# Re-spaced layer-norm tail of the closing windows: normalise split across two windows on the scalar engine, Newton and statistics steps spread over four chunks on the vector engine

A Trainium2 kernel in raw Bass, reviewed for correctness before it was run.

## The reference

~~~python
import numpy as np
import jax
import jax.numpy as jnp
def _softmax(x, axis=-1):
    return jax.nn.softmax(x, axis=axis)
def _gelu(x):
    return jax.nn.gelu(x, approximate=True)
def _silu(x):
    return jax.nn.silu(x)
def _sigmoid(x):
    return jax.nn.sigmoid(x)
def _layernorm(x, axis=-1, eps=1e-05):
    m = jnp.mean(x, axis=axis, keepdims=True)
    v = jnp.var(x, axis=axis, keepdims=True)
    return (x - m) / jnp.sqrt(v + eps)
def _scatter_add(tgt, idx, src, axis=0):
    return tgt.at[idx].add(src)
def _segment_sum(src, seg, n):
    return jax.ops.segment_sum(src, seg, n)
kernel_name = 'mk_adj_resnorm_d1_adj_r2_3fdbcf'
def setup_inputs(seed: int=0):
    np.random.seed(seed)
    _w = jnp.asarray
    def _rec_inputs():
        import jax
        import jax.numpy as jnp
        _gk = jax.random.key(seed)
        x = -0.000929 + 1 * jax.random.normal(jax.random.fold_in(_gk, 1), (8192, 128), jnp.float32)
        _a = jax.random.bernoulli(jax.random.fold_in(_gk, 2), 0.000976562, (8192, 8192))
        _a = jnp.logical_or(_a, jnp.eye(8192, dtype=bool))
        _af = _a.astype(jnp.float32)
        _af = _af * jax.random.uniform(jax.random.fold_in(_gk, 3), (8192, 8192), jnp.float32, 0.05, 1)
        adj = _af
        return (x, adj)
    x, adj = _rec_inputs()
    def _L0_gnn_setup():
        import jax, jax.numpy as jnp
        import numpy as np
        N = 4096
        D = 128
        key = jax.random.key(seed)
        kx, ka, kw1, kw2 = jax.random.split(key, 4)
        x = jax.random.normal(kx, (N, D), dtype=jnp.float32)
        A = jax.random.uniform(ka, (N, N), dtype=jnp.float32)
        s = 0.05
        W1 = jax.random.normal(kw1, (D, D), dtype=jnp.float32) * s
        b1 = jnp.zeros((D,), dtype=jnp.float32)
        W2 = jax.random.normal(kw2, (D, D), dtype=jnp.float32) * s
        b2 = jnp.zeros((D,), dtype=jnp.float32)
        return {'x': x, 'A': A, 'W1': W1, 'b1': b1, 'W2': W2, 'b2': b2}
    _L0_gnn_all = _L0_gnn_setup()
    _L0_gnn_in = {k: v for k, v in _L0_gnn_all.items() if k in ('W1', 'b1', 'W2', 'b2')}
    del _L0_gnn_all
    return {'x': x, 'adj': adj, 'L0_gnn_W1': _L0_gnn_in['W1'], 'L0_gnn_b1': _L0_gnn_in['b1'], 'L0_gnn_W2': _L0_gnn_in['W2'], 'L0_gnn_b2': _L0_gnn_in['b2']}
def reference(x, adj, L0_gnn_W1, L0_gnn_b1, L0_gnn_W2, L0_gnn_b2):
    import jax
    import jax.numpy as jnp
    def _L0_gnn_ref(x, A, W1, b1, W2, b2):
        import jax, jax.numpy as jnp
        import numpy as np
        N = 4096
        D = 128
        h = jax.nn.relu(jnp.matmul(A, jnp.matmul(x, W1)) + b1)
        h = jax.nn.relu(jnp.matmul(A, jnp.matmul(h, W2)) + b2)
        return h
    x = _layernorm(x + _L0_gnn_ref(x, adj, L0_gnn_W1, L0_gnn_b1, L0_gnn_W2, L0_gnn_b2), axis=-1)
    return x
_drawn_inputs = setup_inputs
def setup_inputs(seed=0):
    import zlib
    import numpy as np
    out = dict(_drawn_inputs(seed))
    spreads = {'L0_gnn_b1': (0.0, 0.1), 'L0_gnn_b2': (0.0, 0.1)}
    factors = {}
    for name, (base, spread) in spreads.items():
        noise = np.random.default_rng([zlib.crc32(name.encode()), seed]).standard_normal(out[name].shape)
        drawn = base * np.exp(spread * noise) if base else spread * noise
        out[name] = jnp.asarray(drawn.astype(out[name].dtype))
    for name, factor in factors.items():
        out[name] = (out[name] * factor).astype(out[name].dtype)
    return out
~~~

## The kernel before

This version passed the check below.

~~~python
from contextlib import ExitStack
import concourse.bass as bass
from concourse import mybir
ALU = mybir.AluOpType
ACT = mybir.ActivationFunctionType
F32 = mybir.dt.float32
F32R = mybir.dt.float32r
P = 128
D = 128
BLOCK = 512
TILES = BLOCK // P
HALF = 2
CHUNKS = TILES // HALF
RING = 4
GROUP = 2
LAGS = 6
ALIGN = 32
EARLY = 4
EPS = 1e-5
LAYER1, FUSED, AGAIN = "layer1", "fused", "again"
def row_plan(phase, blocks):
    known = GROUP * phase
    own, ahead = list(range(known, known + GROUP)), list(range(known + GROUP, blocks))
    single = [(LAYER1, None, kb) for kb in (ahead[:-1] + own + ahead[-1:] if phase else own + ahead)]
    again = [(AGAIN, q, kb) for q in range(phase) for kb in range(known - GROUP, known)]
    fused = [(FUSED, None, kb) for kb in range(known)]
    begin = single[:-2][:2]
    light = begin + again + single[len(begin):-2]
    paired = len(light) - (EARLY if GROUP * (phase + 1) == blocks else 0)
    plan, used = [], 0
    for n, block in enumerate(light):
        plan.append(block)
        while used < min(len(fused), len(fused) * (n + 1) // paired):
            plan.append(fused[used])
            used += 1
    return plan + single[-2:]
def kept_column(j, c, blocks):
    return blocks - 2 * HALF * (c + 1) + j * HALF
def columns_kept(phase, blocks):
    return sum(GROUP * (phase + 1) <= kept_column(0, c, blocks) for c in range(GROUP))
class Row:
    def __init__(self, phase, blocks):
        self.phase, self.start = phase, GROUP * phase
        self.chunks = [(kind, q, kb, half) for kind, q, kb in row_plan(phase, blocks) for half in range(CHUNKS)]
        self.first, self.last = {}, {}
        for n, (kind, q, _, _) in enumerate(self.chunks):
            sums = {LAYER1: ["one"], FUSED: ["one", "two"], AGAIN: [q]}[kind]
            for s in sums:
                self.first.setdefault(s, n)
                self.last[s] = n
        self.leaving = sorted((s for s in self.last if s != "one"), key=lambda s: self.last[s])
        assert all(self.last[s] + RING < len(self.chunks) for s in self.leaving)
        assert len(self.chunks) % RING == 0
        self.last_of_column = {kb: n for n, (kind, _, kb, _) in enumerate(self.chunks) if kind == FUSED}
        self.keeps = {n: kb - self.start for n, (kind, _, kb, _) in enumerate(self.chunks)
                      if kind == LAYER1 and kb - self.start < columns_kept(phase, blocks)}
        self.rereads = {n: kb - self.start + GROUP for n, (kind, q, kb, _) in enumerate(self.chunks)
                        if kind == AGAIN and q == phase - 1
                        and kb - self.start + GROUP < columns_kept(phase - 1, blocks)}
        loaded = [n for n in range(len(self.chunks)) if n not in self.rereads]
        self.loads = [sum(m % RING == s for m in loaded) for s in range(RING)]
        self.loads_before = {n: sum(m % RING == n % RING for m in loaded if m < n) for n in loaded}
        self.load_after = {}
        for n in loaded:
            after = [m for m in loaded if m < n and m % RING == n % RING] or [n - RING]
            if n in self.keeps:
                after += [m for m, c in self.rereads.items() if c == self.keeps[n]
                          and self.chunks[m][3] == self.chunks[n][3]]
                assert max(after) < n
            self.load_after[n] = max(after)
    def leaving_before(self, n):
        return [s for s in self.leaving if self.last[s] + RING == n]
    def row_of(self, q, r):
        return r + (GROUP * q - self.start)
def gnn_kernel(nc, a_t, x_t, w1, b1, w2, b2, ident, out):
    blocks = x_t.shape[1] // BLOCK
    phases = blocks // GROUP
    rows = [Row(p, blocks) for p in range(phases)]
    per_row = [len(r.chunks) for r in rows]
    in_dram = blocks * CHUNKS
    begins = [GROUP * sum(per_row[:p]) for p in range(phases + 1)]
    leaves = [GROUP * sum(len(r.leaving) for r in rows[:p]) for p in range(phases + 1)]
    loads_begin = [[GROUP * sum(r.loads[s] for r in rows[:p]) for s in range(RING)] for p in range(phases + 1)]
    early = range(2 * GROUP, blocks - GROUP, 2)
    closing = [(kb, half) for kb in range(blocks - GROUP, blocks) for half in range(CHUNKS)]
    assert len(closing) == RING and blocks % 2 == 0 and GROUP == HALF == 2 and BLOCK == HALF * CHUNKS * P
    with ExitStack() as ctx:
        def sb(name, shape, dt=F32):
            return ctx.enter_context(nc.sbuf_tensor(name, shape, dt))
        def psum(name, shape):
            return ctx.enter_context(nc.psum_tensor(name, shape, F32))
        def sem(name):
            return ctx.enter_context(nc.semaphore(name))
        base_of_y = -(-nc.sbuf_base // ALIGN) * ALIGN
        y_hi = sb("y_hi", [P, blocks, BLOCK], F32R)
        y_lo = sb("y_lo", [P, blocks, BLOCK], F32R)
        z_hi = sb("z_hi", [P, blocks, BLOCK], F32R)
        z_lo = sb("z_lo", [P, blocks, BLOCK], F32R)
        size = blocks * BLOCK * mybir.dt.size(F32)
        y_place = [nc.alloc_sbuf_tensor_at(f"y_place{h}", [P, blocks, BLOCK], F32, offset=base_of_y + h * size)
                   for h in range(CHUNKS)]
        z_place = [nc.alloc_sbuf_tensor_at(f"z_place{h}", [P, blocks, BLOCK], F32, offset=base_of_y + (2 + h) * size)
                   for h in range(CHUNKS)]
        a_raw = sb("a_raw", [P, RING, HALF, BLOCK])
        a_hi = sb("a_hi", [P, RING, HALF, BLOCK], F32R)
        a_lo = sb("a_lo", [P, RING, HALF, BLOCK], F32R)
        side = sb("side", [P, blocks, BLOCK])
        row_t = sb("row_t", [P, 2, BLOCK])
        x_again = sb("x_again", [P, 2, BLOCK])
        result = sb("result", [P, 2, BLOCK])
        w1_sb = sb("w1_sb", [P, D])
        w2_sb = sb("w2_sb", [P, D])
        id_sb = sb("id_sb", [P, P])
        bias = sb("bias", [P, 2])
        stats = sb("stats", [P, TILES, 6])
        mean_var = sb("mean_var", [P, TILES, 2])
        eps = sb("eps", [P, 1])
        deviation = sb("deviation", [P, TILES])
        guess = sb("guess", [P, TILES])
        newton = sb("newton", [P, TILES])
        inverse = sb("inverse", [P, TILES])
        shift = sb("shift", [P, TILES])
        one = psum("one", [P, 2, BLOCK])
        two = psum("two", [P, BLOCK])
        again = psum("again", [P, 2, BLOCK])
        small = psum("small", [P, 2, BLOCK])
        w1_in, weights_in, eps_set = sem("w1_in"), sem("weights_in"), sem("eps_set")
        x_in = [sem(f"x_in{g}") for g in range(blocks)]
        a_in = [sem(f"a_in{s}") for s in range(RING)]
        early_in = sem("early_in")
        kept_waits = sem("kept_waits")
        a_hi_made = sem("a_hi_made")
        a_lo_made = sem("a_lo_made")
        a_used = sem("a_used")
        y_summed, y_hi_made, y_lo_made = sem("y_summed"), sem("y_hi_made"), sem("y_lo_made")
        h1_made = sem("h1_made")
        z_summed, z_hi_made, z_lo_made = sem("z_summed"), sem("z_hi_made"), sem("z_lo_made")
        two_left = sem("two_left")
        h2_summed, h2_made = sem("h2_summed"), sem("h2_made")
        x_again_in = [sem(f"x_again_in{s}") for s in range(2)]
        residual_made, turned, measured = sem("residual_made"), sem("turned"), sem("measured")
        variance_made, rooted, inverted = sem("variance_made"), sem("rooted"), sem("inverted")
        shift_made, result_made = sem("shift_made"), sem("result_made")
        stored = [sem(f"stored{s}") for s in range(2)]
        def turns(eng, turn):
            for p, row in enumerate(rows):
                if p in (0, phases - 1):
                    for j in range(GROUP):
                        turn(row, j * per_row[p] + begins[p], j + row.start, p > 0 or j > 0)
                    continue
                with eng.Fori(0, GROUP) as j:
                    turn(row, j * per_row[p] + begins[p], j + row.start, True)
        def windows(eng, window):
            def at(w):
                window(w, w % 2, lambda lag: 0 <= w - lag < blocks)
            for w in range(LAGS):
                at(w)
            with eng.Fori(LAGS // 2, blocks // 2 - 1) as i:
                for parity in range(2):
                    window(i * 2 + parity, parity, lambda lag: True)
            for w in range(blocks - 2, blocks + LAGS):
                at(w)
        def closing_base(w):
            return w * len(closing) + begins[phases]
        def kept(j, c, half):
            return z_place[half][:, bass.ds(kept_column(j, c, blocks), HALF), :]
        def from_y(column, half):
            return y_place[half][:, bass.ds(column, HALF), :]
        def raw(n, row, r):
            _, _, kb, half = row.chunks[n]
            if n in row.keeps or n in row.rereads:
                return kept(r - row.start, row.keeps.get(n, row.rereads.get(n)), half)
            if row.phase == phases - 1 and r == blocks - 1 and kb >= blocks - GROUP:
                return from_y((kb - (blocks - GROUP)) * HALF, half)
            return a_raw[:, n % RING, :, :]
        def is_early(parity, w, n):
            kb = closing[n][0]
            return parity == 0 and kb == blocks - GROUP and (w in early if isinstance(w, int) else True)
        def is_last(w):
            return isinstance(w, int) and w == blocks - 1
        def windows_with(n, w, parity):
            if n >= CHUNKS:
                return w
            if isinstance(w, int):
                return w - sum(e < w for e in early)
            return (w - parity) // 2 + early[0] // 2
        def raw_closing(n, w, parity):
            kb, half = closing[n]
            if is_last(w):
                return from_y((kb - (blocks - GROUP)) * HALF, half)
            return from_y(w, half) if is_early(parity, w, n) else a_raw[:, n % RING, :, :]
        block = ctx.enter_context(nc.Block())
        @block.sync
        def _(sp):
            def load(n, place, chunk, after=None):
                if after is not None:
                    sp.wait_ge(a_lo_made, after)
                sp.dma_start(place, a_t[chunk, :, :, :]).then_inc(a_in[n % RING], 16)
            def load_x(kb):
                sp.dma_start(side[:, kb, :], x_t[:, kb * BLOCK:(kb + 1) * BLOCK]).then_inc(x_in[kb], 16)
            def turn(row, base, r, later):
                if not later:
                    sp.dma_start(w1_sb[:, :], w1).then_inc(w1_in, 16)
                    load_x(0)
                    load_x(1)
                last = row.phase == phases - 1 and r == blocks - 1
                for n, (kind, q, kb, half) in enumerate(row.chunks):
                    of = row.row_of(q, r) if kind == AGAIN else r
                    for w in early:
                        if last and n == min(row.last_of_column[w + 1] + 2 * RING, len(row.chunks) - 1):
                            sp.wait_ge(a_used, base + row.last_of_column[w + 1] + 1)
                            for h in range(CHUNKS):
                                sp.dma_start(from_y(w, h), a_t[w * in_dram + CHUNKS * (blocks - GROUP) + h, :, :, :])\
                                    .then_inc(early_in, 16)
                    if last and kind == LAYER1 and half == 0:
                        column = (kb - (blocks - GROUP)) * HALF + 1
                        sp.wait_ge(a_used, base + row.last_of_column[column] + 1)
                    if n not in row.rereads:
                        load(n, raw(n, row, r), of * in_dram + (CHUNKS * kb + half),
                             None if not later and n < RING else base + (row.load_after[n] + 1))
                    if not later and n == 0:
                        sp.dma_start(w2_sb[:, :], w2).then_inc(weights_in, 16)
                        sp.dma_start(bias[:, 0:1], b1).then_inc(weights_in, 16)
                        sp.dma_start(bias[:, 1:2], b2).then_inc(weights_in, 16)
                        sp.dma_start(id_sb[:, :], ident).then_inc(weights_in, 16)
                    if not later and half == 0 and kb + 2 < blocks:
                        load_x(kb + 2)
            turns(sp, turn)
            def window(w, parity, has):
                for n, (kb, half) in enumerate(closing):
                    if has(0) and not is_last(w) and not is_early(parity, w, n):
                        skipped = parity == 1 and n < CHUNKS and (not isinstance(w, int) or w - 1 in early)
                        load(n, a_raw[:, n % RING, :, :], w * in_dram + (CHUNKS * kb + half),
                             None if skipped else closing_base(w) + (n - RING + 1))
                    if n == 3 and has(5):
                        sp.wait_ge(result_made, w - 4)
                        sp.dma_start(out[w - 5, :, :], result[:, 1 - parity, :]).then_inc(stored[1 - parity], 16)
                    if n == 3 and has(2):
                        if has(4):
                            sp.wait_ge(residual_made, w - 3)
                        sp.dma_start(x_again[:, parity, :], x_t[:, bass.ds((w - 2) * BLOCK, BLOCK)])\
                            .then_inc(x_again_in[parity], 16)
            windows(sp, window)
            for parity in range(2):
                sp.wait_ge(stored[parity], 16 * (blocks // 2))
        @block.scalar
        def _(act):
            def round_chunk(n, base, place, loads, in_register=False, first=False):
                if loads is not None:
                    act.wait_ge(a_in[n % RING], loads)
                if not first:
                    act.wait_ge(a_used, base + (n - RING + 1))
                if in_register:
                    act.sem_inc(kept_waits, 1)
                nc.scalar.copy(a_hi[:, n % RING, :, :], place).then_inc(a_hi_made, 1)
            def round_y(kb):
                act.wait_ge(y_summed, kb + 1)
                nc.scalar.copy(y_hi[:, kb, :], small[:, kb % 2, :]).then_inc(y_hi_made, 1)
            def round_z(r):
                act.wait_ge(z_summed, r + 1)
                nc.scalar.copy(z_hi[:, bass.ds(r, 1), :], small[:, 0:1, :]).then_inc(z_hi_made, 1)
            def relu_h2(r):
                act.wait_ge(h2_summed, r + 1)
                h2_t = side[:, bass.ds(r, 1), :]
                nc.scalar.activation(h2_t, h2_t, ACT.Relu, bias=bias[:, 1:2]).then_inc(h2_made, 1)
            nc.scalar.preload_act_table(ACT.Sqrt)
            def turn(row, base, r, later):
                for n in range(len(row.chunks)):
                    if later and n == 6:
                        round_z(r - 1)
                    if not later and n < 2:
                        round_y(n)
                    if not later and n >= 5 and n % 2 == 1:
                        round_y(n // 2)
                    loads = None
                    if n not in row.rereads:
                        before = (r - row.start) * row.loads[n % RING] + loads_begin[row.phase][n % RING]
                        loads = before * 16 + 16 * (row.loads_before[n] + 1)
                    round_chunk(n, base, raw(n, row, r), loads, n in row.keeps and not isinstance(r, int),
                                not later and n < RING)
            turns(act, turn)
            def window(w, parity, has):
                for n in range(len(closing)):
                    if n == 0 and has(1) and not has(2):
                        round_z(blocks - 1)
                    if n == 1 and has(0) and has(2) or n == 0 and not has(0) and has(1):
                        relu_h2(w - 2)
                    if n == 2 and has(4):
                        act.wait_ge(shift_made, w - 3)
                        if has(6):
                            act.wait_ge(stored[parity], w * 8 - (32 + 8 * parity))
                    if n >= 2 and has(4):
                        for t in range(TILES // 2 * (n - 2), TILES // 2 * (n - 1)):
                            cols = slice(t * D, (t + 1) * D)
                            scaled = nc.scalar.activation(result[:, parity, cols], one[:, parity, cols], ACT.Identity,
                                                          scale=inverse[:, t:t + 1], bias=shift[:, t:t + 1])
                        if n == 3:
                            scaled.then_inc(result_made, 1)
                    if n == 3 and not has(0) and has(1):
                        relu_h2(w - 1)
                    if n == 3 and has(3):
                        if not has(4):
                            act.wait_ge(eps_set, 1)
                        act.wait_ge(variance_made, w - 2)
                        nc.scalar.activation(deviation[:, :], mean_var[:, :, 1], ACT.Sqrt, bias=eps[:, 0:1])\
                            .then_inc(rooted, 1)
                    if has(0):
                        if is_last(w):
                            loads = None
                        elif is_early(parity, w, n):
                            loads = None
                            if isinstance(w, int) and w == early[0]:
                                act.wait_ge(early_in, 16 * CHUNKS * len(early))
                        else:
                            loads = (windows_with(n, w, parity) + (loads_begin[phases][n] + 1)) * 16
                        round_chunk(n, closing_base(w), raw_closing(n, w, parity), loads)
            windows(act, window)
        @block.vector
        def _(dve):
            def rest_of_chunk(n, base, place):
                dve.wait_ge(a_hi_made, base + (n + 1))
                nc.vector.tensor_tensor(a_lo[:, n % RING, :, :], place, a_hi[:, n % RING, :, :],
                                        ALU.subtract).then_inc(a_lo_made, 1)
            def rest_of_y(kb):
                dve.wait_ge(y_hi_made, kb + 1)
                nc.vector.tensor_tensor(y_lo[:, kb, :], small[:, kb % 2, :], y_hi[:, kb, :],
                                        ALU.subtract).then_inc(y_lo_made, 1)
            def rest_of_z(r):
                dve.wait_ge(z_hi_made, r + 1)
                nc.vector.tensor_tensor(z_lo[:, bass.ds(r, 1), :], small[:, 0:1, :], z_hi[:, bass.ds(r, 1), :],
                                        ALU.subtract).then_inc(z_lo_made, 1)
            def make_h1(r, chunks, parity):
                dve.wait_ge(weights_in, 64)
                dve.wait_ge(a_used, chunks)
                nc.vector.tensor_scalar(row_t[:, 0, :], one[:, parity, :], bias[:, 0:1], 0.0, ALU.add, ALU.max)\
                    .then_inc(h1_made, 1)
            def take_out(s, row, base, r):
                dve.wait_ge(a_used, base + (row.last[s] + 1))
                of = r if s == "two" else row.row_of(s, r)
                total = side[:, bass.ds(of, 1), :]
                part = two[:, None, :] if s == "two" else again[:, s % 2:s % 2 + 1, :]
                if s == "two" or row.phase == 1:
                    nc.vector.tensor_copy(total, part).then_inc(two_left, 1)
                else:
                    nc.vector.tensor_tensor(total, part, total, ALU.add).then_inc(two_left, 1)
            nc.vector.memset(eps[:, :], EPS).then_inc(eps_set, 1)
            dve.wait_ge(eps_set, 1)
            nc.vector.memset(shift[:, :], 0.0).then_inc(two_left, 1)
            def turn(row, base, r, later):
                for n in range(len(row.chunks)):
                    if later and n == 3:
                        make_h1(r - 1, base, bass.ds((r - 1) % 2, 1))
                    if later and n == 6:
                        rest_of_z(r - 1)
                    if not later and n < 2:
                        rest_of_y(n)
                    if not later and n >= 5 and n % 2 == 1:
                        rest_of_y(n // 2)
                    for s in row.leaving_before(n):
                        take_out(s, row, base, r)
                    rest_of_chunk(n, base, raw(n, row, r))
            turns(dve, turn)
            def window(w, parity, has):
                for n in range(len(closing)):
                    if n == 3 and has(0) and not has(1):
                        make_h1(blocks - 1, begins[phases], slice((blocks - 1) % 2, (blocks - 1) % 2 + 1))
                    if n == 0 and has(1) and not has(2):
                        rest_of_z(blocks - 1)
                    if n == 0 and has(4):
                        dve.wait_ge(rooted, w - 3)
                        if has(5):
                            dve.wait_ge(result_made, w - 4)
                        nc.vector.reciprocal(guess[:, :], deviation[:, :]).then_inc(inverted, 1)
                        dve.wait_ge(inverted, w * 4 - 15)
                        nc.vector.scalar_tensor_tensor(out=newton[:, :], in0=mean_var[:, :, 1], scalar=EPS,
                                                       in1=guess[:, :], op0=ALU.add, op1=ALU.mult)\
                            .then_inc(inverted, 1)
                        dve.wait_ge(inverted, w * 4 - 14)
                        nc.vector.scalar_tensor_tensor(out=newton[:, :], in0=newton[:, :], scalar=-0.5,
                                                       in1=guess[:, :], op0=ALU.mult, op1=ALU.mult)\
                            .then_inc(inverted, 1)
                        dve.wait_ge(inverted, w * 4 - 13)
                        nc.vector.scalar_tensor_tensor(out=inverse[:, :], in0=newton[:, :], scalar=1.5,
                                                       in1=guess[:, :], op0=ALU.add, op1=ALU.mult)\
                            .then_inc(inverted, 1)
                        dve.wait_ge(inverted, w * 4 - 12)
                        nc.vector.scalar_tensor_tensor(out=shift[:, :], in0=mean_var[:, :, 0], scalar=-1.0,
                                                       in1=inverse[:, :], op0=ALU.mult, op1=ALU.mult)\
                            .then_inc(shift_made, 1)
                    if n == 1 and has(3):
                        dve.wait_ge(turned, w - 2)
                        for t in range(TILES):
                            last = nc.vector.bn_stats(stats[:, t, :], one[:, 1 - parity, t * D:(t + 1) * D])
                        last.then_inc(measured, 1)
                        dve.wait_ge(measured, w - 2)
                    if n == (3 if has(0) else 0) and has(1):
                        dve.wait_ge(a_used, closing_base(w))
                        total = side[:, bass.ds(w - 1, 1), :]
                        nc.vector.tensor_tensor(total, again[:, 1 - parity:2 - parity, :], total, ALU.add)\
                            .then_inc(h2_summed, 1)
                    if has(0):
                        rest_of_chunk(n, closing_base(w), raw_closing(n, w, parity))
                    if n == 1 and has(3):
                        for t in range(TILES):
                            last = nc.vector.bn_aggr(mean_var[:, t, :], stats[:, t, :])
                        last.then_inc(variance_made, 1)
            windows(dve, window)
        @block.gpsimd
        def _(pool):
            pool.wait_ge(z_summed, blocks)
            pool.wait_ge(weights_in, 64)
            def add_x(r, parity, first=False):
                if not first:
                    pool.wait_ge(turned, r - 1)
                pool.wait_ge(h2_made, r + 1)
                pool.wait_ge(x_again_in[parity], r * 8 + (16 - 8 * parity))
                nc.gpsimd.tensor_tensor(row_t[:, parity:parity + 1, :], side[:, bass.ds(r, 1), :],
                                        x_again[:, parity:parity + 1, :], ALU.add).then_inc(residual_made, 1)
            add_x(0, 0, True)
            add_x(1, 1, True)
            with pool.Fori(1, blocks // 2) as i:
                for parity in range(2):
                    add_x(i * 2 + parity, parity)
        @block.tensor
        def _(pe):
            def sum_chunk(n, base, targets, half, kb):
                slot = n % RING
                pe.wait_ge(a_lo_made, base + (n + 1))
                for t in range(HALF):
                    k = (HALF * half + t) * P
                    for total, hi, lo, begins_here, ends_here in targets:
                        nc.tensor.matmul(total, lo[:, kb, k:k + P], a_hi[:, slot, t, :],
                                         start=begins_here and t == 0, stop=False)
                        nc.tensor.matmul(total, hi[:, kb, k:k + P], a_hi[:, slot, t, :], start=False, stop=False)
                        last = nc.tensor.matmul(total, hi[:, kb, k:k + P], a_lo[:, slot, t, :], start=False,
                                                stop=ends_here and t == HALF - 1)
                last.then_inc(a_used, 1)
            def sum_y(kb):
                pe.wait_ge(x_in[kb], 16)
                for t in range(TILES):
                    last = nc.tensor.matmul(small[:, kb % 2, t * D:(t + 1) * D], side[:, kb, t * P:(t + 1) * P],
                                            w1_sb[:, :], start=True, stop=True)
                last.then_inc(y_summed, 1)
            def sum_z(r):
                pe.wait_ge(weights_in, 64)
                pe.wait_ge(h1_made, r + 1)
                for t in range(TILES):
                    last = nc.tensor.matmul(small[:, 0, t * D:(t + 1) * D], row_t[:, 0, t * P:(t + 1) * P],
                                            w2_sb[:, :], start=True, stop=True)
                last.then_inc(z_summed, 1)
            def turn(row, base, r, later):
                if not later:
                    pe.wait_ge(w1_in, 16)
                    sum_y(0)
                    sum_y(1)
                left = (r - row.start) * len(row.leaving) + (leaves[row.phase] + 1)
                parity = r % 2 if row.phase == 0 else pe.snap(r % 2)
                for n, (kind, q, kb, half) in enumerate(row.chunks):
                    targets = []
                    if kind in (LAYER1, FUSED):
                        if not later and half == 0:
                            pe.wait_ge(y_lo_made, kb + 1)
                        targets.append((one[:, bass.ds(parity, 1), :], y_hi, y_lo,
                                        n == row.first["one"], n == row.last["one"]))
                    if kind == FUSED:
                        if n == row.first["two"]:
                            pe.wait_ge(two_left, left)
                        targets.append((two[:, :], z_hi, z_lo, n == row.first["two"], n == row.last["two"]))
                    if kind == AGAIN:
                        if n == row.first[q]:
                            pe.wait_ge(two_left, left + (row.leaving.index(q - 2) + 1 if q >= 2 else 0))
                        targets.append((again[:, q % 2, :], z_hi, z_lo, n == row.first[q], n == row.last[q]))
                    if kind in (FUSED, AGAIN) and half == 0:
                        pe.wait_ge(z_lo_made, kb + 1)
                    sum_chunk(n, base, targets, half, kb)
                    if later and n == 1:
                        sum_z(r - 1)
                    if not later and half == CHUNKS - 1 and kb + 2 < blocks:
                        sum_y(kb + 2)
            turns(pe, turn)
            def window(w, parity, has):
                for n, (kb, half) in enumerate(closing):
                    if has(0):
                        if n == 0 and has(2):
                            pe.wait_ge(h2_summed, w - 1)
                        elif n == 0:
                            pe.wait_ge(two_left, leaves[phases] + 1)
                        if kb == blocks - 1 and half == 0 and not has(1):
                            pe.wait_ge(z_lo_made, blocks)
                        sum_chunk(n, closing_base(w), [(again[:, parity, :], z_hi, z_lo, n == 0, n == RING - 1)],
                                  half, kb)
                        if n == 1 and not has(1):
                            sum_z(blocks - 1)
                    if n == 3 and has(2):
                        pe.wait_ge(residual_made, w - 1)
                        if has(4):
                            pe.wait_ge(result_made, w - 3)
                        for t in range(TILES):
                            last = nc.tensor.transpose(one[:, parity, t * D:(t + 1) * D],
                                                       row_t[:, parity, t * P:(t + 1) * P], id_sb[:, :])
                        last.then_inc(turned, 1)
            windows(pe, window)
def kernel(x, adj, L0_gnn_W1, L0_gnn_b1, L0_gnn_W2, L0_gnn_b2):
    import numpy as np
    import concourse.bacc as bacc
    from concourse.bass_utils import run_bass_kernel_spmd
    n = adj.shape[0]
    blocks = n // BLOCK
    a_t = np.asarray(adj).reshape(blocks, BLOCK, blocks, CHUNKS, HALF, P).transpose(0, 2, 3, 5, 4, 1)
    arrays = {
        "a_t": np.ascontiguousarray(a_t).reshape(blocks * blocks * CHUNKS, P, HALF, BLOCK),
        "x_t": np.ascontiguousarray(np.asarray(x).T),
        "w1": np.asarray(L0_gnn_W1),
        "b1": np.asarray(L0_gnn_b1).reshape(D, 1),
        "w2": np.asarray(L0_gnn_W2),
        "b2": np.asarray(L0_gnn_b2).reshape(D, 1),
        "ident": np.eye(P, dtype=np.float32),
    }
    nc = bacc.Bacc("TRN2", target_bir_lowering=False, num_devices=1, dynamic_dma_scratch_size=2048)
    ins = [nc.dram_tensor(name, a.shape, F32, kind="ExternalInput").ap() for name, a in arrays.items()]
    out = nc.dram_tensor("out", (blocks, P, BLOCK), F32, kind="ExternalOutput").ap()
    gnn_kernel(nc, *ins, out)
    result = run_bass_kernel_spmd(nc, [arrays], core_ids=[0]).results[0]["out"]
    return np.asarray(result).reshape(blocks, P, TILES, D).transpose(0, 2, 1, 3).reshape(n, D)
~~~

## The change

The closing windows interleave the last four adjacency chunks of each row with a pipelined residual and layer norm. The change takes the serial chain of reciprocal and Newton steps out of the first chunk and spreads it over the window, so that the vector engine delays the chunk remainders less. The scalar engine now rounds its chunk before it waits on statistics. It normalises half of a row at the end of one window and the other half at the start of the next.

~~~diff
--- before.py
+++ after.py
@@ -262,8 +262,14 @@
             def relu_h2(r):
                 act.wait_ge(h2_summed, r + 1)
                 h2_t = side[:, bass.ds(r, 1), :]
                 nc.scalar.activation(h2_t, h2_t, ACT.Relu, bias=bias[:, 1:2]).then_inc(h2_made, 1)
+            def normalise(parity, half):
+                for t in range(TILES // 2 * half, TILES // 2 * (half + 1)):
+                    cols = slice(t * D, (t + 1) * D)
+                    scaled = nc.scalar.activation(result[:, parity, cols], one[:, parity, cols], ACT.Identity,
+                                                  scale=inverse[:, t:t + 1], bias=shift[:, t:t + 1])
+                return scaled
             nc.scalar.preload_act_table(ACT.Sqrt)
             def turn(row, base, r, later):
                 for n in range(len(row.chunks)):
                     if later and n == 6:
@@ -284,27 +290,10 @@
                     if n == 0 and has(1) and not has(2):
                         round_z(blocks - 1)
                     if n == 1 and has(0) and has(2) or n == 0 and not has(0) and has(1):
                         relu_h2(w - 2)
-                    if n == 2 and has(4):
-                        act.wait_ge(shift_made, w - 3)
-                        if has(6):
-                            act.wait_ge(stored[parity], w * 8 - (32 + 8 * parity))
-                    if n >= 2 and has(4):
-                        for t in range(TILES // 2 * (n - 2), TILES // 2 * (n - 1)):
-                            cols = slice(t * D, (t + 1) * D)
-                            scaled = nc.scalar.activation(result[:, parity, cols], one[:, parity, cols], ACT.Identity,
-                                                          scale=inverse[:, t:t + 1], bias=shift[:, t:t + 1])
-                        if n == 3:
-                            scaled.then_inc(result_made, 1)
                     if n == 3 and not has(0) and has(1):
                         relu_h2(w - 1)
-                    if n == 3 and has(3):
-                        if not has(4):
-                            act.wait_ge(eps_set, 1)
-                        act.wait_ge(variance_made, w - 2)
-                        nc.scalar.activation(deviation[:, :], mean_var[:, :, 1], ACT.Sqrt, bias=eps[:, 0:1])\
-                            .then_inc(rooted, 1)
                     if has(0):
                         if is_last(w):
                             loads = None
                         elif is_early(parity, w, n):
@@ -313,8 +302,21 @@
                                 act.wait_ge(early_in, 16 * CHUNKS * len(early))
                         else:
                             loads = (windows_with(n, w, parity) + (loads_begin[phases][n] + 1)) * 16
                         round_chunk(n, closing_base(w), raw_closing(n, w, parity), loads)
+                    if n == 3 and has(3):
+                        if not has(4):
+                            act.wait_ge(eps_set, 1)
+                        act.wait_ge(variance_made, w - 2)
+                        nc.scalar.activation(deviation[:, :], mean_var[:, :, 1], ACT.Sqrt, bias=eps[:, 0:1])\
+                            .then_inc(rooted, 1)
+                    if n == 3 and has(4):
+                        act.wait_ge(shift_made, w - 3)
+                        if has(6):
+                            act.wait_ge(stored[parity], w * 8 - (32 + 8 * parity))
+                        normalise(parity, 0)
+                    if n == 0 and has(5):
+                        normalise(1 - parity, 1).then_inc(result_made, 1)
             windows(act, window)
         @block.vector
         def _(dve):
             def rest_of_chunk(n, base, place):
@@ -342,8 +344,13 @@
                 if s == "two" or row.phase == 1:
                     nc.vector.tensor_copy(total, part).then_inc(two_left, 1)
                 else:
                     nc.vector.tensor_tensor(total, part, total, ALU.add).then_inc(two_left, 1)
+            def add_sums(w, parity):
+                dve.wait_ge(a_used, closing_base(w))
+                total = side[:, bass.ds(w - 1, 1), :]
+                nc.vector.tensor_tensor(total, again[:, 1 - parity:2 - parity, :], total, ALU.add)\
+                    .then_inc(h2_summed, 1)
             nc.vector.memset(eps[:, :], EPS).then_inc(eps_set, 1)
             dve.wait_ge(eps_set, 1)
             nc.vector.memset(shift[:, :], 0.0).then_inc(two_left, 1)
             def turn(row, base, r, later):
@@ -365,46 +372,48 @@
                     if n == 3 and has(0) and not has(1):
                         make_h1(blocks - 1, begins[phases], slice((blocks - 1) % 2, (blocks - 1) % 2 + 1))
                     if n == 0 and has(1) and not has(2):
                         rest_of_z(blocks - 1)
+                    if n == (3 if has(0) else 0) and has(1):
+                        add_sums(w, parity)
                     if n == 0 and has(4):
                         dve.wait_ge(rooted, w - 3)
-                        if has(5):
-                            dve.wait_ge(result_made, w - 4)
                         nc.vector.reciprocal(guess[:, :], deviation[:, :]).then_inc(inverted, 1)
+                    if n == 1 and has(4):
                         dve.wait_ge(inverted, w * 4 - 15)
                         nc.vector.scalar_tensor_tensor(out=newton[:, :], in0=mean_var[:, :, 1], scalar=EPS,
                                                        in1=guess[:, :], op0=ALU.add, op1=ALU.mult)\
                             .then_inc(inverted, 1)
+                    if n == 2 and has(4):
                         dve.wait_ge(inverted, w * 4 - 14)
                         nc.vector.scalar_tensor_tensor(out=newton[:, :], in0=newton[:, :], scalar=-0.5,
                                                        in1=guess[:, :], op0=ALU.mult, op1=ALU.mult)\
                             .then_inc(inverted, 1)
+                    if n == 2 and has(3):
+                        dve.wait_ge(turned, w - 2)
+                        for t in range(TILES):
+                            last = nc.vector.bn_stats(stats[:, t, :], one[:, 1 - parity, t * D:(t + 1) * D])
+                        last.then_inc(measured, 1)
+                    if n == 2 and has(4):
+                        if has(5):
+                            dve.wait_ge(result_made, w - 4)
                         dve.wait_ge(inverted, w * 4 - 13)
                         nc.vector.scalar_tensor_tensor(out=inverse[:, :], in0=newton[:, :], scalar=1.5,
                                                        in1=guess[:, :], op0=ALU.add, op1=ALU.mult)\
                             .then_inc(inverted, 1)
+                    if n == 3 and has(3):
+                        dve.wait_ge(measured, w - 2)
+                    if n == 3 and has(4):
                         dve.wait_ge(inverted, w * 4 - 12)
                         nc.vector.scalar_tensor_tensor(out=shift[:, :], in0=mean_var[:, :, 0], scalar=-1.0,
                                                        in1=inverse[:, :], op0=ALU.mult, op1=ALU.mult)\
                             .then_inc(shift_made, 1)
-                    if n == 1 and has(3):
-                        dve.wait_ge(turned, w - 2)
-                        for t in range(TILES):
-                            last = nc.vector.bn_stats(stats[:, t, :], one[:, 1 - parity, t * D:(t + 1) * D])
-                        last.then_inc(measured, 1)
-                        dve.wait_ge(measured, w - 2)
-                    if n == (3 if has(0) else 0) and has(1):
-                        dve.wait_ge(a_used, closing_base(w))
-                        total = side[:, bass.ds(w - 1, 1), :]
-                        nc.vector.tensor_tensor(total, again[:, 1 - parity:2 - parity, :], total, ALU.add)\
-                            .then_inc(h2_summed, 1)
-                    if has(0):
-                        rest_of_chunk(n, closing_base(w), raw_closing(n, w, parity))
-                    if n == 1 and has(3):
+                    if n == 3 and has(3):
                         for t in range(TILES):
                             last = nc.vector.bn_aggr(mean_var[:, t, :], stats[:, t, :])
                         last.then_inc(variance_made, 1)
+                    if has(0):
+                        rest_of_chunk(n, closing_base(w), raw_closing(n, w, parity))
             windows(dve, window)
         @block.gpsimd
         def _(pool):
             pool.wait_ge(z_summed, blocks)
~~~

## The check

The check is the build for the chip, then a run in the instruction-level simulator with its race detector on. The run must end, and the outputs must be finite and agree with the reference within bounds. The ways it can end:

A. it passes
B. a data race: two accesses to the same memory (SBUF, PSUM or DRAM) that nothing orders, a PSUM bank conflict among them
C. a semaphore race: a wait that different increments can meet, or an increment or clear that is not ordered with a wait and can change what the wait sees
D. deadlock or hang: instructions wait on each other for ever, whether the build finds the cycle, the simulator stops, or the run times out
E. NaN or inf turns up in an output or on the way
F. wrong values: finite, but they differ from the reference by more than the check allows
G. a read of memory that was never written or still holds another tile's data, or an access out of bounds
H. the build refuses the kernel: no space, an operand or instruction that the hardware rules do not allow, or a check of the builder such as low-precision accumulation
I. the chip stops the program with an error

## The review, before the run

The numbers use `blocks` = 16, so the windows are w = 0..21 and `Fori` covers 6..13. Row r is transposed in window r+2 and measured in r+3. It is scaled in r+4 (half 0, n==3) and r+5 (half 1, n==0), then stored in r+5.

**`result_made` comes later.** This is the main deadlock risk, since row w-5 is now signalled in ACT window w, n==0.
- SP window w, n==3 waits for `w - 4`. ACT reaches that increment after `round_chunk(0)`, whose load SP has already issued.
- DVE window w, n==2 waits for `w - 4`. ACT needs its own window w-1 and `a_used` for chunk 0 of window w-1.
- PE window w waits for `w - 3` before transposing, so it stalls until ACT window w+1, n==0. All four `sum_chunk` calls of window w precede that stall. ACT window w, n==3 needs `variance_made` and `shift_made` from DVE window w. DVE there needs `turned >= w - 2`, which is PE window w-1. The chain goes back one window each time, so there is no cycle.
- Tail: PE at w=17 needs 14 (row 13), given in ACT window 18. Row 15 is signalled at w=20, where `has(5)` holds, and SP stores it at w=20.

**`one` banks.** Half 1 of row w-5 reads `one[:, 1 - parity]` in window w. PE writes row w-3 into that bank only after `result_made >= w - 4`. `bn_stats` reads it after `turned`. ACT, PE and DVE are therefore ordered on each bank; half 0 reads the other bank.

**`inverse`, `shift`.** Half 1 reads them in window w, n==0. DVE rewrites `inverse` at n==2 after `result_made >= w - 4`, and `shift` at n==3. The guard `has(5)` first applies at w=5, where row 0 gives 1.

**`deviation`.** The square root now precedes ACT's `shift_made` wait. It still waits for `variance_made >= w - 2`. That increment follows, in DVE order, the wait `inverted >= w * 4 - 15`, which proves the reciprocal has read `deviation`.

**`inverted` counts.** There are four increments per window. At w=4 the waits are 1, 2, 3, 4; at w=19 they are 61..64. Each read of `guess`, `newton` and `inverse` has its wait. `guess` and `newton` are rewritten only after the `w * 4 - 12` wait of the previous window.

**`stats`.** `bn_stats` at n==2 overwrites what the previous `bn_aggr` read. The `rooted >= w - 3` wait at n==0 covers it through `variance_made`. `measured >= w - 2` orders the new read.

**`mean_var`.** ACT's square-root read in window w-1 is closed by `rooted`. The Newton read is closed by `inverted`. The `shift` instruction reads `mean_var[:, :, 0]`, and `bn_aggr` then overwrites it with no wait between. Previously `bn_stats` and a `measured` wait stood between them. This is a write after a read on one in-order engine. The Trainium skill page on VectorE says the next op does not start until the pipe empties, and its stale-data warning concerns reads after writes. The order should hold, but a detector that demands a semaphore here would object. This place deserves the least trust.

**`result` and `stored`.** The `stored[parity]` wait is `8w-32` or `8w-40`, which is exactly row w-6's store. It precedes half 0, so half 1 is covered too. The next store on that semaphore needs a `result_made` that follows this wait, so two stores never share it in flight.

**`add_sums`.** For w = 1..15 it stays at n==3, and for w=16 at n==0. `relu_h2(14)` and `relu_h2(15)` in ACT window 16 need 15 and 16, both supplied. The PE wait `h2_summed >= w - 1` is met by DVE window w-1.

**Edges.** w=3 does the statistics without Newton, and the guards agree on ACT and DVE. Half 0 at w=5 and half 1 at w=6 straddle the loop entry correctly, as do 13 and 14 at the exit. The parities are Python integers.

**Numerics, shapes, space.** The formulas, operands and allocations are unchanged, and nothing is read before it is written.

A 85%, B 9%, C 1%, D 3%, E 0.5%, F 0.5%, G 0.3%, H 0.5%, I 0.2%.
Forecast: A

## The result

The version failed with a data race.

~~~text
RaceCondition: Single-core race (core 0)
WRITE(mean_var) without proper synchronization with prior op READ(mean_var) which is DVE instruction #896, but this WRITE is only synchronized with DVE instructions through #893.
Prior Instruction I-8406 : DVE TensorScalarPtr wait:S[inverted]>=4 out=[dt.float32@shift_set:[[4, 128], [1, 4]]] in=[dt.float32@mean_var_set:[[8, 128], [2, 4]], -1, dt.float32@inverse_set:[[4, 128], [1, 4]]] op0=AluOpType.mult reverse0=False op1=AluOpType.mult reverse1=False apply_transpose=False is_tensor_scalar_addr=False is_scalar_tensor_tensor=True is_tensor_tensor_scan=False negate_second_output=False  update:S[shift_made]++1
Current Instruction I-8407 : DVE BNStatsAggregate out=[dt.float32@mean_var_set:[[8, 128], [1, 2]]] in=[dt.float32@stats_set:[[24, 128], [1, 6]]] 
~~~

## The repair

A later version passed the same check. Against the failing version:

~~~diff
--- before.py
+++ after.py
@@ -113,9 +113,8 @@
         id_sb = sb("id_sb", [P, P])
         bias = sb("bias", [P, 2])
         stats = sb("stats", [P, TILES, 6])
-        mean_var = sb("mean_var", [P, TILES, 2])
+        mean_var = sb("mean_var", [P, 2, TILES, 2])
         eps = sb("eps", [P, 1])
-        deviation = sb("deviation", [P, TILES])
         guess = sb("guess", [P, TILES])
         newton = sb("newton", [P, TILES])
         inverse = sb("inverse", [P, TILES])
@@ -307,7 +306,7 @@
                         if not has(4):
                             act.wait_ge(eps_set, 1)
                         act.wait_ge(variance_made, w - 2)
-                        nc.scalar.activation(deviation[:, :], mean_var[:, :, 1], ACT.Sqrt, bias=eps[:, 0:1])\
+                        nc.scalar.activation(guess[:, :], mean_var[:, 1 - parity, :, 1], ACT.Sqrt, bias=eps[:, 0:1])\
                             .then_inc(rooted, 1)
                     if n == 3 and has(4):
                         act.wait_ge(shift_made, w - 3)
@@ -377,10 +376,10 @@
                         add_sums(w, parity)
                     if n == 0 and has(4):
                         dve.wait_ge(rooted, w - 3)
-                        nc.vector.reciprocal(guess[:, :], deviation[:, :]).then_inc(inverted, 1)
+                        nc.vector.reciprocal(guess[:, :], guess[:, :]).then_inc(inverted, 1)
                     if n == 1 and has(4):
                         dve.wait_ge(inverted, w * 4 - 15)
-                        nc.vector.scalar_tensor_tensor(out=newton[:, :], in0=mean_var[:, :, 1], scalar=EPS,
+                        nc.vector.scalar_tensor_tensor(out=newton[:, :], in0=mean_var[:, parity, :, 1], scalar=EPS,
                                                        in1=guess[:, :], op0=ALU.add, op1=ALU.mult)\
                             .then_inc(inverted, 1)
                     if n == 2 and has(4):
@@ -404,12 +403,12 @@
                         dve.wait_ge(measured, w - 2)
                     if n == 3 and has(4):
                         dve.wait_ge(inverted, w * 4 - 12)
-                        nc.vector.scalar_tensor_tensor(out=shift[:, :], in0=mean_var[:, :, 0], scalar=-1.0,
+                        nc.vector.scalar_tensor_tensor(out=shift[:, :], in0=mean_var[:, parity, :, 0], scalar=-1.0,
                                                        in1=inverse[:, :], op0=ALU.mult, op1=ALU.mult)\
                             .then_inc(shift_made, 1)
                     if n == 3 and has(3):
                         for t in range(TILES):
-                            last = nc.vector.bn_aggr(mean_var[:, t, :], stats[:, t, :])
+                            last = nc.vector.bn_aggr(mean_var[:, 1 - parity, t, :], stats[:, t, :])
                         last.then_inc(variance_made, 1)
                     if has(0):
                         rest_of_chunk(n, closing_base(w), raw_closing(n, w, parity))
~~~

## Which parts matter

Each of these was run through the same check:

- only the part of the repair at lines 310 to 310 (from `nc.scalar.activation(deviation[:, :], mean_var[:, :, 1], ACT.Sqrt, bia`) of the failing version: was refused by the build ("IndexError: too many indices for AP: access pattern is 3-dimensional, but 4 were indexed /   line 319, in _: windows(act, window) /   line 157, in windows: at(w)")
- only the part of the repair at lines 380 to 383 (from `nc.vector.reciprocal(guess[:, :], deviation[:, :]).then_inc(inverted, `) of the failing version: was refused by the build ("IndexError: too many indices for AP: access pattern is 3-dimensional, but 4 were indexed /   line 416, in _: windows(dve, window) /   line 157, in windows: at(w)")
- only the part of the repair at lines 407 to 407 (from `nc.vector.scalar_tensor_tensor(out=shift[:, :], in0=mean_var[:, :, 0],`) of the failing version: was refused by the build ("IndexError: too many indices for AP: access pattern is 3-dimensional, but 4 were indexed /   line 416, in _: windows(dve, window) /   line 157, in windows: at(w)")
- only the part of the repair at lines 412 to 412 (from `last = nc.vector.bn_aggr(mean_var[:, t, :], stats[:, t, :])`) of the failing version: was refused by the build ("IndexError: too many indices for AP: access pattern is 3-dimensional, but 4 were indexed /   line 416, in _: windows(dve, window) /   line 157, in windows: at(w)")
- the repair without its part at lines 116 to 118 (from `mean_var = sb("mean_var", [P, TILES, 2])`) of the failing version: was refused by the build ("IndexError: too many indices for AP: access pattern is 3-dimensional, but 4 were indexed /   line 319, in _: windows(act, window) /   line 157, in windows: at(w)")
- the repair without its part at lines 407 to 407 (from `nc.vector.scalar_tensor_tensor(out=shift[:, :], in0=mean_var[:, :, 0],`) of the failing version: read memory that it had not written, or went out of bounds ("RuntimeError: Attempt to read data for sbuf tensor mean_var (id: 26) accessed memory that's partially uninitialized")

## Why

The fault is a write-after-read on `mean_var`. Both instructions are on the vector engine, and no wait separates them.

In a closing window w, the changed vector code does this at n == 3:
- it waits `dve.wait_ge(measured, w - 2)`;
- it waits `dve.wait_ge(inverted, w * 4 - 12)`;
- it issues the `shift` instruction, which reads `mean_var[:, :, 0]` and signals `shift_made`;
- it issues `nc.vector.bn_aggr(mean_var[:, t, :], stats[:, t, :])`, which overwrites that memory.

Before that `bn_aggr`, the vector engine waits neither for this window's `shift_made` increment nor for anything it issued after the `shift` instruction. Both waits therefore reach only instructions issued before the read.

The numbers in the message fit. `wait:S[inverted]>=4` is `w * 4 - 12` with w = 4, the first window with `has(4)`. Window 3 runs `bn_aggr` too, but no `shift` instruction precedes it, so window 4 is the first that can collide. The fourth `inverted` increment belongs to the instruction that makes `inverse`. In issue order the tensor instructions after it are the remainder of chunk 2, `add_sums`, and `shift`. If `shift` is #896, `inverse` is #893, which is where the message says synchronisation ends. The other wait, on `measured`, reaches only `bn_stats`, which is earlier still.

The version before had the same two accesses and passed. There `shift` was issued at n == 0. At n == 1 came `bn_stats`, its `measured` increment and `dve.wait_ge(measured, w - 2)`, and only then `bn_aggr`. The signalling instruction came after the read, so waiting for it covered the read. The change moved `bn_stats` ahead of `shift` and kept the `measured` wait, which then no longer ordered this pair.

The repair gives `mean_var` two halves. In window w, `bn_aggr` writes half `1 - parity` and the square root reads that half. The Newton step and `shift` read half `parity`, which the previous window wrote. The flagged pair no longer touches the same bytes. A half is rewritten one window after its last reader. By then the vector engine has waited on `inverted` values signalled by instructions issued after that reader. This cures the hazard rather than hiding it.

The lines that do this are the new shape and the four changed `mean_var` indices. The removal of `deviation`, with the square root written to `guess` and an in-place reciprocal, does not bear on the reported race. Whether it was wanted for SBUF space is not settled. No run isolates it.

The runs of parts do not separate causes:
- Each of the four index parts alone was refused, because it puts four indices on a three-dimensional tensor. The repair without the new shape was refused in the same way.
- The repair without the `shift` index read unwritten memory. `mean_var[:, :, 0]` on the new shape selects tile 0 of both halves. At w = 4 only half 0, written in window 3, holds data.

These show that the shape and the indices belong together. The explanation rests on the message, the instruction order and the version before.

A smaller repair would be `dve.wait_ge(shift_made, w - 3)` before `bn_aggr` when `has(4)` holds; not run. The detector stopped at its first finding, so the failing run does not show whether others lay behind it.

## On a chip

Nothing shown settles it. The Trainium skill's page "VectorE: DVE Perf Modes" measures stale reads after writes on this engine without a semaphore, and says a next instruction that is not held starts before the pipe is empty. It measures no write overtaking an earlier instruction's read, so harm here is neither shown nor excluded.

## The review in hindsight

The review found the exact pair and called it the place that "deserves the least trust", but gave B 9% and forecast A.

The step that went wrong is "This is a write after a read on one in-order engine", followed by "The order should hold". The review added that a detector that demands a semaphore here would object, but gave that little weight. It supported its expectation with a statement about the pipe emptying, which is a claim about the hardware and not about what the detector counts as ordered.

The review already held the decisive facts: `bn_aggr` overwrites "with no wait between", and "Previously `bn_stats` and a `measured` wait stood between them." It did not set this loss against the fact that the earlier order had passed the same detector. In the new order no wait ahead of that `bn_aggr` follows an increment made at or after the `shift` instruction: `measured` is signalled at n == 2, and `w * 4 - 12` is met by the `inverse` instruction.

It also used a stricter standard elsewhere. For `guess` and `newton` it named the wait that proves the last reader finished before the rewrite. The same test applied to `mean_var` fails before any run.

## What to carry to other kernels

When instructions on one engine are reordered, list each buffer's last reader and next writer again, same-engine pairs included. Find between them an explicit drain, or the wait whose increment comes from the reader or from a later compute instruction of the same in-order engine, directly or through another engine that waited for it before its own increment (as `rooted` covers `bn_aggr` through `variance_made`). A wait that keeps its text can lose its effect when its signalling instruction moves ahead of the reader, as `measured` did here. In-order issue did not satisfy this race detector; the version with a second copy of the buffer, alternating by window, and with `inverted` waits between a half's last reader and its rewrite, passed.
